# A change to a kernel

A Trainium2 kernel in raw Bass. Each change is traced through the code before it is run; then its result is given, and at the end why.

## The inputs

From the reference program:

~~~python
kernel_name = 'mk_xattn_seq_d2_seqx_r4_6e86c1'
~~~

The reference program's inputs, by name, type and shape:

~~~text
x: float32 [8, 256, 256]
ctx_1024: float32 [8, 256, 256]
mask_Bx1xSxS2_bk0: bool [8, 1, 256, 256]
mask_Bx1xSxS2_bf1: bool [8, 1, 256, 256]
mask_BxSxS2_ik1: int32 [8, 256, 256]
L0_xattn_sWq: float32 [256, 256]
L0_xattn_sbq: float32 [256]
L0_xattn_sWk: float32 [256, 256]
L0_xattn_sbk: float32 [256]
L0_xattn_sWv: float32 [256, 256]
L0_xattn_sbv: float32 [256]
L0_xattn_sWo: float32 [256, 256]
L0_xattn_sbo: float32 [256]
L0_xattn_cWq: float32 [256, 256]
L0_xattn_cbq: float32 [256]
L0_xattn_cWk: float32 [256, 256]
L0_xattn_cbk: float32 [256]
L0_xattn_cWv: float32 [256, 256]
L0_xattn_cbv: float32 [256]
L0_xattn_cWo: float32 [256, 256]
L0_xattn_cbo: float32 [256]
L0_xattn_W1: float32 [256, 1024]
L0_xattn_b1: float32 [1024]
L0_xattn_W2: float32 [1024, 256]
L0_xattn_b2: float32 [256]
L1_xattn_W_Q: float32 [256, 256]
L1_xattn_W_K: float32 [256, 256]
L1_xattn_W_V: float32 [256, 256]
L1_xattn_W_O: float32 [256, 256]
L1_xattn_gamma: float32 [256]
L1_xattn_beta: float32 [256]
~~~

## The kernel

This version passes the check below. Parts that the changes do not touch are left out, as marked.

~~~python
from contextlib import ExitStack
import numpy as np
import concourse.bass as bass
from concourse import mybir
P = 128
BATCH, TOKENS, WIDTH, HEADS, HIDDEN = 8, 256, 256, 16, 1024
HEAD = WIDTH // HEADS
STAGES = 3
UNITS = STAGES * BATCH
HALVES = WIDTH // P
PAIRS = HEADS // 2
PARTS = 3
HALF_ROWS = PARTS * HEAD
STACK_ROWS = 2 * HALF_ROWS
MAX_ROWS = STACK_ROWS + 4
IMG_WRITES = 16 * 2 * PARTS
STACK_READS = 16 * 4
STACK_PARTS = ((0, 2), (2, 5), (5, 8))
GROUPS = 4
SHIFT = 6
WEIGH_AFTER = 5
AT = {
    "pe_turn_sums": 0, "dve_normalise": (0, 1), "pe_turn_ctx": 2, "act_take_ctx": 3, "pe_project_out": 5,
    "dve_residual": 6, "dve_norm": 5, "pool_rstd": 13, "dve_norm_out": (13, 14, 15), "pe_hidden": (10, 10, 11, 12),
    "act_relu": (9, 9, 11, 11), "pe_ffn_out": (13, 13, 14, 14), "dve_ffn_residual": (13, 14), "pe_turn_max": 2,
    "act_max_hi": 1, "dve_max_lo": 2, "act_hand_over": 4, "dve_allow": 12, "pe_count": 3, "dve_masks": (3, 4, 6),
    "pe_q": 4, "dve_take_q": 4, "act_part_q": 5, "pool_lo_q": 8, "pe_k": 6, "act_take_k": 6, "act_part_k": 7,
    "pool_lo_k": 8, "pe_v": 10, "dve_take_v": 10, "act_x_hi": 0, "pool_x_lo": 0,
}
SCALE = HEAD ** -0.5
BIG = 1.0e30
HUGE = 3.0e38
EPS = 1e-5
NEWTON = 3
NEWTON_OPS = 4 * NEWTON
F32 = mybir.dt.float32
F32R = mybir.dt.float32r
BF16 = mybir.dt.bfloat16
U8 = mybir.dt.uint8
I32 = mybir.dt.int32
ALU = mybir.AluOpType
ACT = mybir.ActivationFunctionType
class Unit:
    def __init__(self, n, n_min, p):
        self.n, self.p = n, p
        self.u = n * 2 + p
        self.u_min = 2 * n_min + p
        self.stage = self.u_min // BATCH
        self.valid = 0 <= self.u_min < UNITS
        self.batch = self.u - BATCH * self.stage
def reached(eng, sem, unit, per, count, back=0):
    least = per * (unit.u_min - back) + count
    if unit.u_min - back >= 0 and least > 0:
        eng.wait_ge(sem, unit.u * per + (count - per * back))
def landed(eng, sem, unit, per, back=0):
    if unit.u_min - 2 * back >= 0:
        eng.wait_ge(sem[unit.p], (unit.n - back + 1) * per)
def apart(eng, sem):
    eng.sem_inc(sem, 1)
AHEAD = (2, 1, 0, -1, -2)
def steps(aheads):
    def work(i):
        out = []
        for par in range(2):
            for ahead in aheads:
                u = 2 * i + par + ahead
                has_stage = ahead in (3, 2, -2) and 0 <= u < UNITS
                out.append((u // BATCH if has_stage else 0 <= u < UNITS, u >= 2))
        return out
# ... lines 70 to 75 left out
    return runs
def run_steps(eng, body, before=None, aheads=AHEAD):
    for run, (first, end) in enumerate(steps(aheads)):
        if before and run in before:
            before[run]()
        def two_steps(i):
            for par in range(2):
                def at(ahead):
                    o = par + ahead
                    return Unit(i + o // 2, first + o // 2, o % 2)
                body(*[at(ahead) for ahead in aheads])
# ... lines 87 to 91 left out
def head_of(slot):
    return slot // 2 + (slot % 2) * PAIRS
def build(nc, t):
    ctx = ExitStack()
    with ctx:
        def sb(name, shape, dt=F32):
            return ctx.enter_context(nc.sbuf_tensor(name, shape, dt))
        def sem(name):
            return ctx.enter_context(nc.semaphore(name))
        def sem2(name):
            return [sem(f"{name}{p}") for p in range(2)]
        def two(name, shape, dt=F32):
            return [sb(f"{name}{p}", shape, dt) for p in range(2)]
        w = [{c: sb(f"w{c}{s}", [P, 2, HALVES, WIDTH], F32R) for c in "qkv"} for s in range(STAGES)]
# ... lines 106 to 115 left out
        ident = sb("ident", [P, P])
        ones = sb("ones", [P, P], BF16)
        max_sign = sb("max_sign", [P, HEADS])
        xq = two("xq", [P, HALVES, TOKENS])
        xkv = two("xkv", [P, HALVES, TOKENS])
        xq_parts = sb("xq_parts", [P, 2, HALVES, TOKENS], F32R)
        xkv_parts = sb("xkv_parts", [P, 2, HALVES, TOKENS], F32R)
        raw32 = sb("raw32", [P, 2, HALVES, TOKENS], I32)
        raw_words = raw32[:, :, :, 0:TOKENS // 4]
        raw8 = raw32[:].bitcast(U8)[:, :, :, 0:TOKENS]
        allow = sb("allow", [P, 2, HALVES, TOKENS], BF16)
        some = sb("some", [P, TOKENS], BF16)
        none = sb("none", [P, TOKENS], BF16)
        some_big = sb("some_big", [P, HALVES])
        bias = two("bias", [P, HALVES, TOKENS], BF16)
        ident16 = sb("ident16", [P, P], BF16)
        bias_a = two("bias_a", [P, HALVES, TOKENS], BF16)
        v_a = two("v_a", [P, HALVES, WIDTH])
        qf = sb("qf", [P, HALVES, TOKENS])
        kf = sb("kf", [P, HALVES, TOKENS])
        q_parts = sb("q_parts", [P, 2, HALVES, TOKENS], F32R)
        k_parts = sb("k_parts", [P, 2, HALVES, TOKENS], F32R)
        q_stack = two("q_stack", [P, PAIRS, TOKENS], F32R)
        k_stack = two("k_stack", [P, HEADS, TOKENS], F32R)
        mx = two("mx", [P, HALVES, HEADS])
        m_parts = sb("m_parts", [HEADS, 2, TOKENS], F32R)
        probs = sb("probs", [P, 2, 4, HALVES * TOKENS])
        bias_c = two("bias_c", [P, HALVES * TOKENS], BF16)
        v_c = two("v_c", [P, HALVES, HEADS, 32])
        sums = two("sums", [P, GROUPS, TOKENS])
# ... lines 146 to 156 left out
        def bank(name):
            return ctx.enter_context(nc.psum_tensor(name, [P, 512], F32))
# ... lines 159 to 162 left out
        ps_d = [bank(f"ps_d{i}") for i in range(2)]
        x_wait = nc.dram_tensor("x_wait", [UNITS, WIDTH, TOKENS], F32).ap()
        q_img = nc.dram_tensor("q_img", [2, PARTS, HEAD, PAIRS, HALVES, TOKENS], F32).ap()
        k_img = nc.dram_tensor("k_img", [2, PARTS, HEAD, PAIRS, HALVES, TOKENS], F32).ap()
        m_img = nc.dram_tensor("m_img", [2, 2, 2, PAIRS, TOKENS], F32).ap()
        first_in, signs_in, wo_in = sem("first_in"), sem("signs_in"), sem("wo_in")
        late_in, ffn_in = sem("late_in"), sem("ffn_in")
        w_hi, w_lo_first, w_lo, x_hi, x_lo = sem("w_hi"), sem("w_lo_first"), sem("w_lo"), sem("x_hi"), sem("x_lo")
        const_set, signs_set, k_zeroed = sem("const_set"), sem("signs_set"), sem2("k_zeroed")
        in_ready, mask_ready = sem2("in_ready"), sem2("mask_ready")
        img_written = sem2("img_written")
        stack_ready = [sem2(f"stack_ready_{g}_") for g in range(len(STACK_PARTS))]
        m_written, m_ready = sem2("m_written"), sem2("m_ready")
        res_ready, stored = sem2("res_ready"), sem2("stored")
        count_mm, q_mm, k_mm, v_mm = sem("count_mm"), sem("q_mm"), sem("k_mm"), sem("v_mm")
        m_turned, s_mm, t_mm, pv_mm = sem("m_turned"), sem("s_mm"), sem("t_mm"), sem("pv_mm")
        sums_turned, ctx_turned, o_mm = sem("sums_turned"), sem("ctx_turned"), sem("o_mm")
        hid_mm, ffn_mm = sem("hid_mm"), sem("ffn_mm")
        allow_set, some_set, none_set, big_set = sem("allow_set"), sem("some_set"), sem("none_set"), sem("big_set")
        bias_a_set, bias_set, q_out, v_out = sem("bias_a_set"), sem("bias_set"), sem("q_out"), sem("v_out")
        max_set, m_lo, rcp_set, normed = sem("max_set"), sem("m_lo"), sem("rcp_set"), sem("normed")
        y_set, d_half_done, handed_v = sem("y_set"), sem("d_half_done"), sem("handed_v")
        d_done, ln_stats, ln_aggr, ln_gamma, ln_out = (
            sem("d_done"), sem("ln_stats"), sem("ln_aggr"), sem("ln_gamma"), sem("ln_out"))
        k_out, q_hi, k_hi, m_hi, exp_done = sem("k_out"), sem("q_hi"), sem("k_hi"), sem("m_hi"), sem("exp_done")
        sums_out, ctx_out, handed, relu_done = sem("sums_out"), sem("ctx_out"), sem("handed"), sem("relu_done")
        q_lo, k_lo, rstd_set = sem("q_lo"), sem("k_lo"), sem("rstd_set")
        dve_passed, pool_passed, sp_passed = sem("dve_passed"), sem("pool_passed"), sem("sp_passed")
        guess, seen_set = sem("guess"), sem("seen_set")
        FIRST, LATE = 5, 4 * (STAGES - 1) + 2 + 1 + 2
        def col(stage, which):
            if stage == 2:
                return zero_col
            o = (3 * stage + "qko".index(which)) * HALVES
            return cols[:, o:o + HALVES]
        def landing(s, c):
            i = "qkv".index(c)
            if s == 0:
                return probs[:, 0, i].rearrange("p (t e) -> p t e", t=HALVES)
            if s == 1:
                return w1[:].rearrange("p t (n e) -> p (t n) e", e=WIDTH)[:, HALVES * i:HALVES * (i + 1)]
            return w2[:, HALVES * i:HALVES * (i + 1)]
        def feat(ap):
            return ap.rearrange("(t p) q -> p t q", p=P)
        block = ctx.enter_context(nc.Block())
        @block.sync
        def _(sp):
            sp.dma_start(landing(0, "q"), feat(t["wq0"])).then_inc(first_in, 16)
            sp.dma_start(cols[:], t["cols"]).then_inc(first_in, 16)
            def load(a):
                reached(sp, x_lo, a, 2, 2, back=2)
                apart(sp, sp_passed)
                x_in = t["x"][a.batch] if a.stage == 0 else x_wait[a.u]
                if a.stage > 0:
                    landed(sp, stored, a, 16, back=BATCH // 2)
                    apart(sp, sp_passed)
                if a.stage == 0:
                    for t_ in range(HALVES):
                        sp.dma_start(xq[a.p][:, t_], x_in[t_ * P:(t_ + 1) * P]).then_inc(in_ready[a.p], 16)
                else:
                    sp.dma_start(xq[a.p][:], feat(x_in)).then_inc(in_ready[a.p], 16)
                    sp.dma_start(xkv[a.p][:], feat(t["ctx"][a.batch])).then_inc(in_ready[a.p], 16)
            def load_mask(a):
                reached(sp, allow_set, a, 2, 2, back=1)
                apart(sp, sp_passed)
                raw = raw32 if a.stage == 2 else raw_words
                for o in range(2):
                    sp.dma_start(raw[:, o], t[f"mask{a.stage}"][a.batch, o].rearrange("(t p) q -> p t q", p=P)
                                 ).then_inc(mask_ready[a.p], 16)
            def write_stacks(a):
                for ready in stack_ready:
                    landed(sp, ready, a, STACK_READS, back=1)
                    apart(sp, sp_passed)
                for parts, img, part, places, done in ((q_parts, q_img, 0, (0, 1), q_hi), (q_parts, q_img, 1, (2,), q_lo),
                                                       (k_parts, k_img, 0, (0, 2), k_hi), (k_parts, k_img, 1, (1,), k_lo)):
                    reached(sp, done, a, 1, 1)
                    apart(sp, sp_passed)
                    for c in places:
                        sp.dma_start(img[a.p, c].rearrange("r j t q -> j r (t q)"),
                                     parts[:, part].bitcast(F32).rearrange("p t q -> p (t q)")
                                     ).then_inc(img_written[a.p], 16)
# ... lines 244 to 273 left out
            def load_res(d):
                landed(sp, stored, d, 16, back=1)
                apart(sp, sp_passed)
                x_in = t["x"][d.batch] if d.stage == 0 else x_wait[d.u]
                sp.dma_start(res[d.p][:], feat(x_in)).then_inc(res_ready[d.p], 16)
            def store(d):
                if d.stage == 2:
                    eng_out = t["out"][d.batch].rearrange("(t p) e -> p t e", p=P)
                    sp.wait_ge(ln_out, d.batch + 1)
                    apart(sp, sp_passed)
                    sp.dma_start(eng_out, res[d.p][:]).then_inc(stored[d.p], 16)
                else:
                    reached(sp, d_done, d, 1, 1)
                    apart(sp, sp_passed)
                    sp.dma_start(feat(x_wait[d.u + BATCH]), res[d.p][:]
                                 ).then_inc(stored[d.p], 16)
            def step(a_next, a, b, c, c_before, d):
                if b.valid:
                    read_stacks(b, 1)
# ... lines 293 to 307 left out
            def load_first():
                load(Unit(0, 0, 0))
                load_mask(Unit(0, 0, 0))
                load(Unit(0, 0, 1))
            run_steps(sp, step, {0: load_first}, (3,) + AHEAD)
            for p in range(2):
                sp.wait_ge(stored[p], 16 * UNITS // 2)
        @block.tensor
        def _(pe):
            mm = nc.tensor.matmul
            def count_keys(a):
                reached(pe, allow_set, a, 2, 1)
                reached(pe, some_set, a, 1, 1, back=1)
                reached(pe, big_set, a, 1, 1, back=1)
                reached(pe, normed, a, 2, 2, back=4)
                for k in range(HALVES):
                    mm(ps_d[1][:, 0:TOKENS], ones[:], allow[:, 0, k, :], start=(k == 0), stop=(k == HALVES - 1))
                for q in range(HALVES):
                    for k in range(HALVES):
                        last = mm(ps_d[1][:, TOKENS + 2 * q:TOKENS + 2 * q + 2], allow[:, 0, k, q * P:(q + 1) * P],
                                  ones[:, 0:2], start=(k == 0), stop=(k == HALVES - 1))
                last.then_inc(count_mm, 1)
            passes = [(k, left, right) for left, right in ((0, 0), (0, 1), (1, 0)) for k in range(HALVES)]
            def project(stationary, moving, done):
                for m in range(HALVES):
                    for i, (k, left, right) in enumerate(passes):
                        last = mm(ps_a[:, m * TOKENS:(m + 1) * TOKENS], stationary[:, left, k, m * P:(m + 1) * P],
                                  moving[:, right, k, :], start=(i == 0), stop=(i == len(passes) - 1))
                last.then_inc(done, 1)
            def project_q(a):
                if a.u_min == 0:
                    pe.wait_ge(w_lo_first, 1)
                reached(pe, x_lo, a, 2, 2)
                reached(pe, v_out, a, 1, 1, back=1)
                reached(pe, m_lo, a, 1, 1, back=2)
                project(w[a.stage]["q"], xq_parts, q_mm)
            def project_k(a):
                if a.u_min == 0:
                    pe.wait_ge(w_lo_first, 2)
                reached(pe, q_out, a, 2, 2)
                project(w[a.stage]["k"], xkv_parts if a.stage else xq_parts, k_mm)
            def project_v(a):
                if a.u_min == 0:
                    pe.wait_ge(w_lo_first, 3)
                reached(pe, k_out, a, 2, 2)
                project(xkv_parts if a.stage else xq_parts, w[a.stage]["v"], v_mm)
            def scores(b, slot):
                for g, (first, _) in enumerate(STACK_PARTS):
                    if slot == 2 * first:
                        landed(pe, stack_ready[g], b, STACK_READS)
                reached(pe, max_set, b, 2 * HEADS, 2 * slot - 2)
                if slot < 2:
                    reached(pe, max_set, b, 2 * HEADS, 2 * HEADS + 2 * slot - 2, back=1)
                for q in range(HALVES):
                    last = mm(ps_s[slot % 2][:, q * TOKENS:(q + 1) * TOKENS],
                              q_stack[b.p][0:STACK_ROWS, slot // 2, q * P:(q + 1) * P],
                              k_stack[b.p][0:STACK_ROWS, head_of(slot), :], start=True, stop=True)
                last.then_inc(s_mm, 1)
            def turn_max(c):
                if c.u_min == 0:
                    pe.wait_ge(signs_in, 32)
                reached(pe, max_set, c, 2 * HEADS, 2 * HEADS)
                reached(pe, v_out, c, 1, 1)
                if c.u_min + 1 < UNITS:
                    reached(pe, v_out, c, 1, 2)
                for q in range(HALVES):
                    last = nc.tensor.transpose(ps_a[0:HEADS, q * P:(q + 1) * P], mx[c.p][:, q, :], ident[:])
                last.then_inc(m_turned, 1)
            def scores_less_max(c, slot):
                if slot == 0:
# ... lines 378 to 385 left out
                for k in range(HALVES):
                    last = mm(ps_t[slot % 2][:, k * TOKENS:(k + 1) * TOKENS],
                              k_stack[c.p][0:MAX_ROWS, head_of(slot), k * P:(k + 1) * P],
                              q_stack[c.p][0:MAX_ROWS, slot // 2, :], start=False, stop=(k == HALVES - 1),
                              skip_group_check=True)
                last.then_inc(t_mm, 1)
            def weigh_values(c, g):
                reached(pe, exp_done, c, HEADS, 4 * g + 4)
                if g == 0:
                    reached(pe, handed, c, 2, 2)
                if g % 2 == 0:
                    reached(pe, sums_out, c, 2, g // 2)
                for k in range(HALVES):
                    for j in range(4):
                        last = mm(ps_o[32 * j:32 * j + 32, (g % 2) * TOKENS:(g % 2 + 1) * TOKENS],
                                  v_c[c.p][:, k, 4 * g + j, :], probs[:, g % 2, j, k * TOKENS:(k + 1) * TOKENS],
                                  start=(k == 0), stop=(k == HALVES - 1), tile_position=(0, 32 * j))
                last.then_inc(pv_mm, 1)
            def turn_sums(d):
                reached(pe, sums_out, d, 2, 2)
                reached(pe, d_done, d, 1, 1, back=1)
                for q in range(HALVES):
                    for g in range(GROUPS):
                        last = nc.tensor.transpose(ps_d[q][:, g * P:(g + 1) * P],
                                                   sums[d.p][:, g, q * P:(q + 1) * P], ident[:])
                last.then_inc(sums_turned, 1)
            def turn_ctx(d):
                reached(pe, normed, d, 2, 2)
                for f in range(HALVES):
                    for q in range(HALVES):
                        last = nc.tensor.transpose(ps_d[0][:, f * TOKENS + q * P:f * TOKENS + (q + 1) * P],
                                                   ctx_tok[:, q, f * P:(f + 1) * P], ident[:])
                last.then_inc(ctx_turned, 1)
            def project_out(d):
                reached(pe, ctx_out, d, 1, 1)
                if d.u_min + 4 < UNITS:
                    reached(pe, some_set, d, 1, 5)
                    reached(pe, big_set, d, 1, 5)
                w_out = wo[d.stage]
                if d.stage < 2:
                    for m in range(HALVES):
                        for k in range(HALVES):
                            last = mm(ps_d[1][:, m * TOKENS:(m + 1) * TOKENS], w_out[:, k, m * P:(m + 1) * P],
                                      ctx_feat[:, k, :], start=(k == 0), stop=(k == HALVES - 1))
                else:
                    landed(pe, res_ready, d, 16)
                    for m in range(HALVES):
                        for k in range(HALVES):
                            mm(ps_d[1][:, m * WIDTH:(m + 1) * WIDTH], ctx_feat[:, k, m * P:(m + 1) * P],
                               w_out[:, k, :], start=(k == 0), stop=False, skip_group_check=True)
                        for k in range(HALVES):
                            last = mm(ps_d[1][:, m * WIDTH + k * P:m * WIDTH + (k + 1) * P],
                                      res[d.p][:, k, m * P:(m + 1) * P], ident[:], start=False,
                                      stop=(k == HALVES - 1), skip_group_check=True)
                last.then_inc(o_mm, 1)
            def hidden(d, m2):
                if m2 == 0 and d.u_min == BATCH:
# ... lines 443 to 447 left out
                for m in range(2):
                    for k in range(HALVES):
                        o = (2 * m2 + m) * P
                        last = mm(ps_d[m2 % 2][:, m * TOKENS:(m + 1) * TOKENS], w1[:, k, o:o + P],
                                  res[d.p][:, k, :], start=(k == 0), stop=(k == HALVES - 1))
                last.then_inc(hid_mm, 1)
            def ffn_out(d, piece):
                m, part = divmod(piece, 2)
                if piece == 0:
                    pe.wait_ge(relu_done, (d.batch + 1) * 8)
                for k in range(4 * part, 4 * part + 4):
                    last = mm(ps_d[m][:, 0:TOKENS], w2[:, k, m * P:(m + 1) * P],
                              hid[:, k, :], start=(k == 0), stop=(k == HIDDEN // P - 1))
                if part == 1:
                    last.then_inc(ffn_mm, 1)
            def step(a, b, c, c_before, d):
                for k in range(HEADS):
                    if d.valid and k == AT["pe_turn_sums"]:
                        turn_sums(d)
                    if c.valid and k == AT["pe_turn_max"]:
                        turn_max(c)
                    if a.valid and k == AT["pe_count"]:
                        count_keys(a)
                    if a.valid and k == AT["pe_q"]:
                        project_q(a)
                    if a.valid and k == AT["pe_k"]:
                        project_k(a)
                    if a.valid and k == AT["pe_v"]:
                        project_v(a)
                    if b.valid:
                        scores(b, k)
                    if k < SHIFT and c_before.valid:
# ... lines 480 to 498 left out
            def all_of_late():
                pe.wait_ge(late_in, 16 * LATE)
                pe.wait_ge(w_lo, 3 * (STAGES - 1))
# ... lines 502 to 504 left out
        def _(dve):
            nc.vector.memset(zero_col[:], 0.0).then_inc(const_set, 1)
            nc.vector.memset(ones[:], 1.0).then_inc(const_set, 1)
            for p in range(2):
                nc.vector.memset(v_c[p][:, :, :, HEAD:32], 1.0).then_inc(const_set, 1)
            nc.vector.memset(k_stack[0][0:STACK_ROWS].bitcast(F32), 0.0).then_inc(k_zeroed[0], 1)
            dve.wait_ge(signs_in, 32)
            nc.vector.tensor_copy(ident16[:], ident[:]).then_inc(signs_set, 1)
            dve.wait_ge(const_set, 4)
            def set_allow(a):
                landed(dve, mask_ready, a, 32)
                reached(dve, count_mm, a, 1, 1, back=1)
                reached(dve, bias_a_set, a, 1, 1, back=1)
                reached(dve, bias_set, a, 2, 2, back=1)
                raw, blocked = (raw32, 1.0) if a.stage == 2 else (raw8, 0.0)
                for o in range(2):
                    nc.vector.tensor_scalar(allow[:, o], raw[:, o], blocked, None,
                                            ALU.not_equal).then_inc(allow_set, 1)
            def set_some(a):
                reached(dve, count_mm, a, 1, 1)
                reached(dve, q_out, a, 2, 2, back=1)
                reached(dve, bias_a_set, a, 1, 1, back=1)
                nc.vector.tensor_scalar(some[:], ps_d[1][:, 0:TOKENS], 1.0, None, ALU.min).then_inc(some_set, 1)
                nc.vector.tensor_scalar(
                    some_big[:], ps_d[1][:, TOKENS:TOKENS + 4].rearrange("p (q two) -> p q two", two=2)[:, :, 0],
                    1.0, BIG, ALU.min, ALU.mult).then_inc(big_set, 1)
            def set_bias(a):
                reached(dve, some_set, a, 1, 1)
                nc.vector.tensor_scalar(none[:], some[:], -1.0, 1.0, ALU.mult, ALU.add).then_inc(none_set, 1)
                reached(dve, big_set, a, 1, 1)
                reached(dve, allow_set, a, 2, 2)
                reached(dve, max_set, a, 2 * HEADS, 2 * HEADS, back=2)
                for q in range(HALVES):
                    nc.vector.tensor_scalar(bias[a.p][:, q], allow[:, 1, q], some_big[:, q:q + 1],
                                            some_big[:, q:q + 1], ALU.mult, ALU.subtract).then_inc(bias_set, 1)
            def set_bias_a(a):
                reached(dve, none_set, a, 1, 1)
                reached(dve, handed, a, 2, 2, back=2)
                nc.vector.tensor_tensor(bias_a[a.p][:], allow[:, 0], none[:, None, :].broadcast_to([P, HALVES, TOKENS]),
                                        ALU.max).then_inc(seen_set, 1)
                reached(dve, seen_set, a, 1, 1)
                nc.vector.tensor_scalar(bias_a[a.p][:], bias_a[a.p][:], BIG, -BIG, ALU.mult, ALU.add
                                        ).then_inc(bias_a_set, 1)
            def take_q(a):
                reached(dve, q_mm, a, 1, 1)
                reached(dve, q_lo, a, 1, 1, back=1)
                for m in range(HALVES):
                    nc.vector.scalar_tensor_tensor(out=qf[:, m], in0=ps_a[:, m * TOKENS:(m + 1) * TOKENS],
                                                   scalar=col(a.stage, "q")[:, m:m + 1], in1=some[:],
                                                   op0=ALU.add, op1=ALU.mult).then_inc(q_out, 1)
            def take_v(a):
                reached(dve, v_mm, a, 1, 1)
                reached(dve, handed, a, 2, 2, back=2)
                values = ps_a[:].rearrange("p (m e) -> p m e", m=HALVES)
                if a.stage == 2:
                    nc.vector.tensor_copy(v_a[a.p][:], values).then_inc(v_out, 1)
                else:
                    nc.vector.tensor_tensor(v_a[a.p][:], values,
                                            bv[:, a.stage:a.stage + 1, :].broadcast_to([P, HALVES, WIDTH]),
                                            ALU.add).then_inc(v_out, 1)
            def row_max(b, slot):
                reached(dve, s_mm, b, HEADS, slot + 1)
                if slot == 0:
                    reached(dve, bias_set, b, 2, 2)
                    reached(dve, m_turned, b, 1, 1, back=2)
                h = head_of(slot)
                apart(dve, dve_passed)
                for q in range(HALVES):
                    at = ps_s[slot % 2][:, q * TOKENS:(q + 1) * TOKENS]
                    nc.vector.tensor_tensor_reduce(at, at, bias[b.p][:, q], 1.0, -HUGE, ALU.add, ALU.max,
                                                   mx[b.p][:, q, h:h + 1]).then_inc(max_set, 1)
            def max_lo(c):
                reached(dve, m_hi, c, 1, 1)
                nc.vector.tensor_tensor(m_parts[:, 1], ps_a[0:HEADS, 0:TOKENS], m_parts[:, 0].bitcast(F32),
                                        ALU.subtract).then_inc(m_lo, 1)
            def normalise(d, q):
                reached(dve, sums_turned, d, 1, 1)
                reached(dve, normed, d, 2, 2, back=1)
                nc.vector.reciprocal(rcp[:, q], ps_d[q][:].rearrange("p (s c) -> p s c", c=32)[:, :, HEAD]
                                     ).then_inc(rcp_set, 1)
                reached(dve, ctx_turned, d, 1, 1, back=1)
                reached(dve, rcp_set, d, 2, q + 1)
                of = ps_d[q][:].rearrange("p (j t c) -> p j t c", t=2, c=32)
                to = ctx_tok[:, q].rearrange("p (t j r) -> p j t r", t=2, r=HEAD)
                by = rcp[:, q].rearrange("p (j t) -> p j t", t=2)
                nc.vector.tensor_tensor(to, of[:, :, :, 0:HEAD], by[:, :, :, None].broadcast_to([P, PAIRS, 2, HEAD]),
                                        ALU.mult).then_inc(normed, 1)
            def residual(d):
                reached(dve, o_mm, d, 1, 1)
                landed(dve, res_ready, d, 16)
                for m in range(HALVES):
                    out = nc.vector.scalar_tensor_tensor(out=res[d.p][:, m], in0=ps_d[1][:, m * TOKENS:(m + 1) * TOKENS],
                                                         scalar=col(d.stage, "o")[:, m:m + 1], in1=res[d.p][:, m],
                                                         op0=ALU.add, op1=ALU.add)
                    if d.stage == 1:
                        out.then_inc(y_set, 1)
                    else:
                        out.then_inc(d_done if m == HALVES - 1 else d_half_done, 1)
            def ffn_residual(d, m):
                dve.wait_ge(ffn_mm, d.batch * 2 + (m + 1))
                if m == 0:
                    dve.wait_ge(y_set, (d.batch + 1) * 2)
                out = nc.vector.scalar_tensor_tensor(out=res[d.p][:, m], in0=ps_d[m][:, 0:TOKENS],
                                                     scalar=b2[:, m:m + 1], in1=res[d.p][:, m],
                                                     op0=ALU.add, op1=ALU.add)
                out.then_inc(d_done if m == HALVES - 1 else d_half_done, 1)
            def norm(d):
                reached(dve, o_mm, d, 1, 1)
                for m in range(HALVES):
                    nc.vector.bn_stats(stats[:, m], ps_d[1][:, m * WIDTH:(m + 1) * WIDTH]).then_inc(ln_stats, 1)
                for m in range(HALVES):
                    dve.wait_ge(ln_stats, d.batch * 2 + (m + 1))
                    apart(dve, dve_passed)
                    nc.vector.bn_aggr(aggr[:, m], stats[:, m]).then_inc(ln_aggr, 1)
                dve.wait_ge(ln_aggr, (d.batch + 1) * 2)
                nc.vector.tensor_scalar(var_eps[:], aggr[:, :, 1], EPS, None, ALU.add).then_inc(guess, 1)
                dve.wait_ge(guess, d.batch * 3 + 1)
                nc.vector.tensor_scalar(guess_bits[:], var_eps[:].bitcast(I32), 1, None,
                                        ALU.logical_shift_right).then_inc(guess, 1)
                dve.wait_ge(guess, d.batch * 3 + 2)
                nc.vector.tensor_scalar(rstd[:, 0].bitcast(I32), guess_bits[:], -1.0, float(0x5F3759DF),
                                        ALU.mult, ALU.add).then_inc(guess, 1)
            def norm_out(d, part):
                dve.wait_ge(rstd_set, (d.batch + 1) * NEWTON_OPS)
                if part == 0:
                    landed(dve, res_ready, d, 16)
                    for m in range(HALVES):
                        out = nc.vector.tensor_scalar(res[d.p][:, m], ps_d[1][:, m * WIDTH:(m + 1) * WIDTH],
                                                      aggr[:, m, 0:1], rstd[:, NEWTON % 2, m:m + 1],
                                                      ALU.subtract, ALU.mult)
                        out.then_inc(d_done if m == HALVES - 1 else d_half_done, 1)
                elif part == 1:
                    reached(dve, d_done, d, 1, 1)
                    reached(dve, d_half_done, d, 1, 1)
                    nc.vector.tensor_tensor(res[d.p][:], res[d.p][:],
                                            gamma[:, None, :].broadcast_to([P, HALVES, WIDTH]),
                                            ALU.mult).then_inc(ln_gamma, 1)
                else:
                    dve.wait_ge(ln_gamma, d.batch + 1)
                    nc.vector.tensor_tensor(res[d.p][:], res[d.p][:],
                                            beta[:, None, :].broadcast_to([P, HALVES, WIDTH]),
                                            ALU.add).then_inc(ln_out, 1)
            def first_allow():
                set_allow(Unit(0, 0, 0))
                for i, c in enumerate("qkv"):
                    dve.wait_ge(w_hi, i + 1)
                    nc.vector.tensor_tensor(w[0][c][:, 1], landing(0, c), w[0][c][:, 0].bitcast(F32), ALU.subtract
                                            ).then_inc(w_lo_first, 1)
            def step(a_next, a, b, c, c_before, d):
                for k in range(HEADS):
                    for q in range(HALVES):
                        if d.valid and k == AT["dve_normalise"][q]:
                            normalise(d, q)
                    if a_next.valid and k == AT["dve_allow"]:
                        set_allow(a_next)
                    if c.valid and k == AT["dve_max_lo"]:
                        max_lo(c)
                    for part, set_part in enumerate((set_some, set_bias, set_bias_a)):
                        if a.valid and k == AT["dve_masks"][part]:
                            set_part(a)
                    if a.valid and k == AT["dve_take_q"]:
                        take_q(a)
                    if a.valid and k == AT["dve_take_v"]:
                        take_v(a)
                    if b.valid:
                        row_max(b, k)
                    if d.valid and d.stage < 2 and k == AT["dve_residual"]:
                        residual(d)
                    if d.valid and d.stage == 2 and k == AT["dve_norm"]:
                        norm(d)
                    for part in range(3):
                        if d.valid and d.stage == 2 and k == AT["dve_norm_out"][part]:
                            norm_out(d, part)
                    for m in range(HALVES):
                        if d.valid and d.stage == 1 and k == AT["dve_ffn_residual"][m]:
# ... lines 680 to 683 left out
        def _(act):
            def take_k(a):
                reached(act, k_mm, a, 1, 1)
                reached(act, k_lo, a, 1, 1, back=1)
                for m in range(HALVES):
                    nc.scalar.activation(kf[:, m], ps_a[:, m * TOKENS:(m + 1) * TOKENS], ACT.Identity,
                                         bias=col(a.stage, "k")[:, m:m + 1]).then_inc(k_out, 1)
            def written_before(a):
                if a.u_min >= 1:
                    before = Unit(a.n - (1 - a.p), (a.u_min - 1) // 2, 1 - a.p)
                    landed(act, img_written, before, IMG_WRITES)
            def split_x(a):
                landed(act, in_ready, a, 32)
                reached(act, v_mm, a, 1, 1, back=1)
                if a.stage == 0:
                    nc.scalar.copy(xq_parts[:, 0], xq[a.p][:]).then_inc(x_hi, 2)
                else:
                    for x, parts in ((xq, xq_parts), (xkv, xkv_parts)):
                        nc.scalar.copy(parts[:, 0], x[a.p][:]).then_inc(x_hi, 1)
            def part_q(a):
                reached(act, q_out, a, 2, 2)
                written_before(a)
                nc.scalar.copy(q_parts[:, 0], qf[:]).then_inc(q_hi, 1)
            def part_k(a):
                reached(act, k_out, a, 2, 2)
                nc.scalar.copy(k_parts[:, 0], kf[:]).then_inc(k_hi, 1)
            def max_hi(c):
                reached(act, m_turned, c, 1, 1)
                if c.u_min >= 1:
                    before = Unit(c.n - (1 - c.p), (c.u_min - 1) // 2, 1 - c.p)
                    landed(act, m_written, before, 32)
                nc.scalar.copy(m_parts[:, 0], ps_a[0:HEADS, 0:TOKENS]).then_inc(m_hi, 1)
            def hand_over(c):
# ... lines 717 to 727 left out
                reached(act, t_mm, c, HEADS, HEADS, back=2)
                nc.scalar.copy(bias_c[c.p][:], bias_a[c.p][:].rearrange("p t q -> p (t q)")).then_inc(handed, 1)
            def exp(c, slot):
                reached(act, t_mm, c, HEADS, slot + 1)
                if slot in (0, 4):
                    reached(act, pv_mm, c, GROUPS, GROUPS - 1 + slot // 4, back=1)
                elif slot % 4 == 0:
                    reached(act, pv_mm, c, GROUPS, slot // 4 - 1)
                nc.scalar.activation(probs[:, slot // 4 % 2, slot % 4], ps_t[slot % 2][:], ACT.Exp,
                                     scale=SCALE).then_inc(exp_done, 1)
            def take_sums(c, half):
                reached(act, pv_mm, c, GROUPS, 2 * half + 2)
                if half == 0:
                    reached(act, sums_turned, c, 1, 1, back=2)
                nc.scalar.copy(sums[c.p][:, 2 * half:2 * half + 2],
                               ps_o[:].rearrange("p (g q) -> p g q", g=2)).then_inc(sums_out, 1)
            def take_ctx(d):
                reached(act, ctx_turned, d, 1, 1)
                reached(act, o_mm, d, 1, 1, back=1)
                nc.scalar.copy(ctx_feat, ps_d[0][:].rearrange("p (t q) -> p t q", t=HALVES)).then_inc(ctx_out, 1)
            def relu(d, m2):
                act.wait_ge(hid_mm, d.batch * 4 + (m2 + 1))
                for m in range(2):
                    nc.scalar.activation(hid[:, 2 * m2 + m], ps_d[m2 % 2][:, m * TOKENS:(m + 1) * TOKENS], ACT.Relu,
                                         bias=b1[:, 2 * m2 + m:2 * m2 + m + 1]).then_inc(relu_done, 1)
            def step(a, b, c, c_before, d):
                for k in range(HEADS):
# ... lines 755 to 785 left out
            for c in "kv":
                act.dma_start(landing(0, c), feat(t[f"w{c}0"])).then_inc(first_in, 16)
            act.dma_start(bv[:, 0, :], t["bv0"].broadcast_to([P, WIDTH])).then_inc(first_in, 16)
            act.dma_start(wo[0][:], feat(t["wo0"])).then_inc(wo_in, 16)
            act.wait_ge(const_set, 4)
# ... lines 791 to 793 left out
            def set_signs():
                act.wait_ge(signs_in, 32)
                for p in range(2):
                    nc.scalar.copy(k_stack[p][STACK_ROWS:P], max_sign[STACK_ROWS:P, :, None].broadcast_to(
                        [P - STACK_ROWS, HEADS, TOKENS])).then_inc(signs_set, 1)
            def split_late():
                act.wait_ge(late_in, 16 * LATE)
                for s in range(1, STAGES):
                    for c in "qkv":
                        nc.scalar.copy(w[s][c][:, 0], landing(s, c)).then_inc(w_hi, 1)
            def load_ffn():
                act.wait_ge(w_lo, 3 * (STAGES - 1))
                for to, name in ((w1, "w1"), (w2, "w2")):
                    act.dma_start(to[:], feat(t[name])).then_inc(ffn_in, 16)
            run_steps(act, step, {3: split_late, 4: load_ffn})
        @block.gpsimd
        def _(pool):
            def lo_x(a):
                for i, (x, parts) in enumerate(((xq, xq_parts), (xkv, xkv_parts))[0:1 if a.stage == 0 else 2]):
                    reached(pool, x_hi, a, 2, 2 if a.stage == 0 else i + 1)
                    nc.gpsimd.tensor_tensor(parts[:, 1], x[a.p][:], parts[:, 0].bitcast(F32), ALU.subtract
                                            ).then_inc(x_lo, 2 if a.stage == 0 else 1)
            def lo_q(a):
                reached(pool, q_hi, a, 1, 1)
                nc.gpsimd.tensor_tensor(q_parts[:, 1], qf[:], q_parts[:, 0].bitcast(F32), ALU.subtract
                                        ).then_inc(q_lo, 1)
            def lo_k(a):
                reached(pool, k_hi, a, 1, 1)
                nc.gpsimd.tensor_tensor(k_parts[:, 1], kf[:], k_parts[:, 0].bitcast(F32), ALU.subtract
                                        ).then_inc(k_lo, 1)
            def rstd_of(d):
                pool.wait_ge(guess, (d.batch + 1) * 3)
                for i in range(NEWTON):
                    now, new = rstd[:, i % 2], rstd[:, (i + 1) % 2]
                    done = d.batch * NEWTON_OPS + 4 * i
                    nc.gpsimd.tensor_tensor(newton[:, 0], now, now, ALU.mult).then_inc(rstd_set, 1)
                    pool.wait_ge(rstd_set, done + 1)
                    nc.gpsimd.tensor_tensor(newton[:, 1], newton[:, 0], var_eps[:], ALU.mult).then_inc(rstd_set, 1)
                    pool.wait_ge(rstd_set, done + 2)
                    apart(pool, pool_passed)
                    nc.gpsimd.tensor_scalar(newton[:, 2], newton[:, 1], -0.5, 1.5, ALU.mult, ALU.add
                                            ).then_inc(rstd_set, 1)
                    pool.wait_ge(rstd_set, done + 3)
                    nc.gpsimd.tensor_tensor(new, newton[:, 2], now, ALU.mult).then_inc(rstd_set, 1)
                    pool.wait_ge(rstd_set, done + 4)
            def step(a, b, c, c_before, d):
                for k in range(HEADS):
                    if a.valid and k == AT["pool_x_lo"]:
                        lo_x(a)
                    if a.valid and k == AT["pool_lo_q"]:
                        lo_q(a)
                    if a.valid and k == AT["pool_lo_k"]:
                        lo_k(a)
                    if d.valid and d.stage == 2 and k == AT["pool_rstd"]:
                        rstd_of(d)
            nc.gpsimd.memset(k_stack[1][0:STACK_ROWS].bitcast(F32), 0.0).then_inc(k_zeroed[1], 1)
            def split_late():
                for i in range(3 * (STAGES - 1)):
                    s, c = 1 + i // 3, "qkv"[i % 3]
                    part = w[s][c]
                    pool.wait_ge(w_hi, 3 + i + 1)
                    nc.gpsimd.tensor_tensor(part[:, 1], landing(s, c), part[:, 0].bitcast(F32), ALU.subtract
                                            ).then_inc(w_lo, 1)
            def load_late():
                for s in range(1, STAGES):
                    for c in "qkvo":
                        to = wo[s][:] if c == "o" else landing(s, c)
                        nc.gpsimd.dma_start(to, feat(t[f"w{c}{s}"])).then_inc(late_in, 16)
                nc.gpsimd.dma_start(bv[:, 1, :], t["bv1"].broadcast_to([P, WIDTH])).then_inc(late_in, 16)
                for to, name in ((b1, "b1"), (b2, "b2")):
                    nc.gpsimd.dma_start(to[:], t[name]).then_inc(late_in, 16)
                for to, name in ((gamma, "gamma"), (beta, "beta")):
                    nc.gpsimd.dma_start(to[:], t[name].broadcast_to([P, WIDTH])).then_inc(late_in, 16)
            run_steps(pool, step, {2: load_late, 3: split_late})
_OUT = ("out", (BATCH, TOKENS, WIDTH))
def kernel(**inputs):
# ... lines 870 to 872 left out
    def columns(v):
        return v.reshape(-1, P).T
    def both(mask):
        return np.stack([np.swapaxes(mask, 1, 2), mask], axis=1)
    def words(mask):
        return np.ascontiguousarray(mask).view(np.int32)
# ... lines 879 to 901 left out
    for name, v in ins.items():
        v = np.ascontiguousarray(v)
        arrays[f"in_{name}"] = v
        tensors[name] = nc.dram_tensor(f"in_{name}", v.shape, mybir.dt.from_np(v.dtype), kind="ExternalInput").ap()
    tensors["out"] = nc.dram_tensor("out", _OUT[1], F32, kind="ExternalOutput").ap()
# ... lines 907 to 909 left out
~~~

## The check

Each version is built for the chip and then run in the instruction-level simulator with its race detector on. The run must end, and the outputs must be finite and agree with the reference within bounds. A version can fail by a data race, a semaphore race, a deadlock, NaN or inf, wrong values, a read of memory that it has not written, or a refusal by the build. The simulator fills memory that was never written with NaN and refuses most reads of bytes that still belong to an earlier tile.

## Change 1, to the kernel above

~~~diff
--- before.py
+++ after.py
@@ -23,12 +23,13 @@
     "pe_turn_sums": 0, "dve_normalise": (0, 1), "pe_turn_ctx": 2, "act_take_ctx": 3, "pe_project_out": 5,
     "dve_residual": 6, "dve_norm": 5, "pool_rstd": 13, "dve_norm_out": (13, 14, 15), "pe_hidden": (10, 10, 11, 12),
     "act_relu": (9, 9, 11, 11), "pe_ffn_out": (13, 13, 14, 14), "dve_ffn_residual": (13, 14), "pe_turn_max": 2,
-    "act_max_hi": 1, "dve_max_lo": 2, "act_hand_over": 4, "dve_allow": 12, "pe_count": 3, "dve_masks": (3, 4, 6),
+    "act_max_hi": 1, "dve_max_lo": 2, "act_hand_over": 4, "dve_keys": 12, "dve_bias": 1, "pe_count": 2, "dve_some": 2, "dve_bias_a": 6,
     "pe_q": 4, "dve_take_q": 4, "act_part_q": 5, "pool_lo_q": 8, "pe_k": 6, "act_take_k": 6, "act_part_k": 7,
     "pool_lo_k": 8, "pe_v": 10, "dve_take_v": 10, "act_x_hi": 0, "pool_x_lo": 0,
 }
 SCALE = HEAD ** -0.5
-BIG = 1.0e30
+BIG = 2.0 ** 100
+ALL_BLOCKED = -TOKENS * BIG
 HUGE = 3.0e38
 EPS = 1e-5
 NEWTON = 3
@@ -123,10 +124,8 @@
         raw32 = sb("raw32", [P, 2, HALVES, TOKENS], I32)
         raw_words = raw32[:, :, :, 0:TOKENS // 4]
         raw8 = raw32[:].bitcast(U8)[:, :, :, 0:TOKENS]
-        allow = sb("allow", [P, 2, HALVES, TOKENS], BF16)
+        keys = sb("keys", [P, HALVES, TOKENS], BF16)
         some = sb("some", [P, TOKENS], BF16)
-        none = sb("none", [P, TOKENS], BF16)
-        some_big = sb("some_big", [P, HALVES])
         bias = two("bias", [P, HALVES, TOKENS], BF16)
         ident16 = sb("ident16", [P, P], BF16)
         bias_a = two("bias_a", [P, HALVES, TOKENS], BF16)
@@ -178,7 +177,7 @@
         m_turned, s_mm, t_mm, pv_mm = sem("m_turned"), sem("s_mm"), sem("t_mm"), sem("pv_mm")
         sums_turned, ctx_turned, o_mm = sem("sums_turned"), sem("ctx_turned"), sem("o_mm")
         hid_mm, ffn_mm = sem("hid_mm"), sem("ffn_mm")
-        allow_set, some_set, none_set, big_set = sem("allow_set"), sem("some_set"), sem("none_set"), sem("big_set")
+        keys_set, some_set = sem("keys_set"), sem("some_set")
         bias_a_set, bias_set, q_out, v_out = sem("bias_a_set"), sem("bias_set"), sem("q_out"), sem("v_out")
         max_set, m_lo, rcp_set, normed = sem("max_set"), sem("m_lo"), sem("rcp_set"), sem("normed")
         y_set, d_half_done, handed_v = sem("y_set"), sem("d_half_done"), sem("handed_v")
@@ -188,7 +187,7 @@
         sums_out, ctx_out, handed, relu_done = sem("sums_out"), sem("ctx_out"), sem("handed"), sem("relu_done")
         q_lo, k_lo, rstd_set = sem("q_lo"), sem("k_lo"), sem("rstd_set")
         dve_passed, pool_passed, sp_passed = sem("dve_passed"), sem("pool_passed"), sem("sp_passed")
-        guess, seen_set = sem("guess"), sem("seen_set")
+        guess = sem("guess")
         FIRST, LATE = 5, 4 * (STAGES - 1) + 2 + 1 + 2
         def col(stage, which):
             if stage == 2:
@@ -223,7 +222,9 @@
                     sp.dma_start(xq[a.p][:], feat(x_in)).then_inc(in_ready[a.p], 16)
                     sp.dma_start(xkv[a.p][:], feat(t["ctx"][a.batch])).then_inc(in_ready[a.p], 16)
             def load_mask(a):
-                reached(sp, allow_set, a, 2, 2, back=1)
+                reached(sp, keys_set, a, 1, 1, back=1)
+                apart(sp, sp_passed)
+                reached(sp, bias_set, a, 1, 1, back=1)
                 apart(sp, sp_passed)
                 raw = raw32 if a.stage == 2 else raw_words
                 for o in range(2):
@@ -315,17 +316,12 @@
         @block.tensor
         def _(pe):
             mm = nc.tensor.matmul
-            def count_keys(a):
-                reached(pe, allow_set, a, 2, 1)
+            def count_blocked(a):
+                reached(pe, keys_set, a, 1, 1)
                 reached(pe, some_set, a, 1, 1, back=1)
-                reached(pe, big_set, a, 1, 1, back=1)
                 reached(pe, normed, a, 2, 2, back=4)
                 for k in range(HALVES):
-                    mm(ps_d[1][:, 0:TOKENS], ones[:], allow[:, 0, k, :], start=(k == 0), stop=(k == HALVES - 1))
-                for q in range(HALVES):
-                    for k in range(HALVES):
-                        last = mm(ps_d[1][:, TOKENS + 2 * q:TOKENS + 2 * q + 2], allow[:, 0, k, q * P:(q + 1) * P],
-                                  ones[:, 0:2], start=(k == 0), stop=(k == HALVES - 1))
+                    last = mm(ps_d[1][:, 0:TOKENS], ones[:], keys[:, k, :], start=(k == 0), stop=(k == HALVES - 1))
                 last.then_inc(count_mm, 1)
             passes = [(k, left, right) for left, right in ((0, 0), (0, 1), (1, 0)) for k in range(HALVES)]
             def project(stationary, moving, done):
@@ -420,7 +416,6 @@
                 reached(pe, ctx_out, d, 1, 1)
                 if d.u_min + 4 < UNITS:
                     reached(pe, some_set, d, 1, 5)
-                    reached(pe, big_set, d, 1, 5)
                 w_out = wo[d.stage]
                 if d.stage < 2:
                     for m in range(HALVES):
@@ -467,7 +462,7 @@
                     if c.valid and k == AT["pe_turn_max"]:
                         turn_max(c)
                     if a.valid and k == AT["pe_count"]:
-                        count_keys(a)
+                        count_blocked(a)
                     if a.valid and k == AT["pe_q"]:
                         project_q(a)
                     if a.valid and k == AT["pe_k"]:
@@ -511,40 +506,26 @@
             dve.wait_ge(signs_in, 32)
             nc.vector.tensor_copy(ident16[:], ident[:]).then_inc(signs_set, 1)
             dve.wait_ge(const_set, 4)
-            def set_allow(a):
+            def blocked_bias(out, a, o):
+                raw, blocked = (raw32, 1.0) if a.stage == 2 else (raw8, 0.0)
+                return nc.vector.tensor_scalar(out, raw[:, o], blocked, -BIG, ALU.is_equal, ALU.mult)
+            def set_keys(a):
                 landed(dve, mask_ready, a, 32)
                 reached(dve, count_mm, a, 1, 1, back=1)
                 reached(dve, bias_a_set, a, 1, 1, back=1)
-                reached(dve, bias_set, a, 2, 2, back=1)
-                raw, blocked = (raw32, 1.0) if a.stage == 2 else (raw8, 0.0)
-                for o in range(2):
-                    nc.vector.tensor_scalar(allow[:, o], raw[:, o], blocked, None,
-                                            ALU.not_equal).then_inc(allow_set, 1)
+                blocked_bias(keys[:], a, 0).then_inc(keys_set, 1)
+            def set_bias(a):
+                reached(dve, max_set, a, 2 * HEADS, 2 * HEADS, back=2)
+                blocked_bias(bias[a.p][:], a, 1).then_inc(bias_set, 1)
             def set_some(a):
                 reached(dve, count_mm, a, 1, 1)
                 reached(dve, q_out, a, 2, 2, back=1)
-                reached(dve, bias_a_set, a, 1, 1, back=1)
-                nc.vector.tensor_scalar(some[:], ps_d[1][:, 0:TOKENS], 1.0, None, ALU.min).then_inc(some_set, 1)
-                nc.vector.tensor_scalar(
-                    some_big[:], ps_d[1][:, TOKENS:TOKENS + 4].rearrange("p (q two) -> p q two", two=2)[:, :, 0],
-                    1.0, BIG, ALU.min, ALU.mult).then_inc(big_set, 1)
-            def set_bias(a):
-                reached(dve, some_set, a, 1, 1)
-                nc.vector.tensor_scalar(none[:], some[:], -1.0, 1.0, ALU.mult, ALU.add).then_inc(none_set, 1)
-                reached(dve, big_set, a, 1, 1)
-                reached(dve, allow_set, a, 2, 2)
-                reached(dve, max_set, a, 2 * HEADS, 2 * HEADS, back=2)
-                for q in range(HALVES):
-                    nc.vector.tensor_scalar(bias[a.p][:, q], allow[:, 1, q], some_big[:, q:q + 1],
-                                            some_big[:, q:q + 1], ALU.mult, ALU.subtract).then_inc(bias_set, 1)
+                nc.vector.tensor_scalar(some[:], ps_d[1][:, 0:TOKENS], ALL_BLOCKED, None, ALU.not_equal
+                                        ).then_inc(some_set, 1)
             def set_bias_a(a):
-                reached(dve, none_set, a, 1, 1)
+                reached(dve, keys_set, a, 1, 1)
                 reached(dve, handed, a, 2, 2, back=2)
-                nc.vector.tensor_tensor(bias_a[a.p][:], allow[:, 0], none[:, None, :].broadcast_to([P, HALVES, TOKENS]),
-                                        ALU.max).then_inc(seen_set, 1)
-                reached(dve, seen_set, a, 1, 1)
-                nc.vector.tensor_scalar(bias_a[a.p][:], bias_a[a.p][:], BIG, -BIG, ALU.mult, ALU.add
-                                        ).then_inc(bias_a_set, 1)
+                nc.vector.tensor_copy(bias_a[a.p][:], keys[:]).then_inc(bias_a_set, 1)
             def take_q(a):
                 reached(dve, q_mm, a, 1, 1)
                 reached(dve, q_lo, a, 1, 1, back=1)
@@ -565,7 +546,7 @@
             def row_max(b, slot):
                 reached(dve, s_mm, b, HEADS, slot + 1)
                 if slot == 0:
-                    reached(dve, bias_set, b, 2, 2)
+                    reached(dve, bias_set, b, 1, 1)
                     reached(dve, m_turned, b, 1, 1, back=2)
                 h = head_of(slot)
                 apart(dve, dve_passed)
@@ -645,7 +626,7 @@
                                             beta[:, None, :].broadcast_to([P, HALVES, WIDTH]),
                                             ALU.add).then_inc(ln_out, 1)
             def first_allow():
-                set_allow(Unit(0, 0, 0))
+                set_keys(Unit(0, 0, 0))
                 for i, c in enumerate("qkv"):
                     dve.wait_ge(w_hi, i + 1)
                     nc.vector.tensor_tensor(w[0][c][:, 1], landing(0, c), w[0][c][:, 0].bitcast(F32), ALU.subtract
@@ -655,13 +636,16 @@
                     for q in range(HALVES):
                         if d.valid and k == AT["dve_normalise"][q]:
                             normalise(d, q)
-                    if a_next.valid and k == AT["dve_allow"]:
-                        set_allow(a_next)
+                    if a_next.valid and k == AT["dve_keys"]:
+                        set_keys(a_next)
                     if c.valid and k == AT["dve_max_lo"]:
                         max_lo(c)
-                    for part, set_part in enumerate((set_some, set_bias, set_bias_a)):
-                        if a.valid and k == AT["dve_masks"][part]:
-                            set_part(a)
+                    if a.valid and k == AT["dve_bias"]:
+                        set_bias(a)
+                    if a.valid and k == AT["dve_some"]:
+                        set_some(a)
+                    if a.valid and k == AT["dve_bias_a"]:
+                        set_bias_a(a)
                     if a.valid and k == AT["dve_take_q"]:
                         take_q(a)
                     if a.valid and k == AT["dve_take_v"]:
~~~

### Trace

1. The hunks, in order.
- AT: `pe_count` 3→2. `dve_masks` (3,4,6) is split into `dve_bias` 1, `dve_some` 2, `dve_bias_a` 6. `dve_allow` becomes `dve_keys` 12.
- Constants: BIG = 2^100, ALL_BLOCKED = -256·2^100.
- Buffers: `allow`, `none`, `some_big` go; `keys` [P,2,256] BF16 comes.
- Semaphores: `allow_set`, `none_set`, `big_set`, `seen_set` go; `keys_set` comes. `bias_set` now rises 1 per unit.
- `load_mask`: waits on `keys_set` and `bias_set` of the unit before.
- `count_blocked`: two matmuls into `ps_d[1][:, 0:256]`.
- `project_out`: loses its `big_set` wait.
- DVE: `set_keys`, `set_bias`, `set_some`, `set_bias_a` are rewritten; `row_max` waits for `bias_set` count 1; `first_allow` and `step` follow.

2. Values. Can a query with every key blocked still come out right? `keys` is -2^100 or -0.0, exact in BF16. The count sums multiples of 2^100 up to 2^108, exact in fp32, and `ALL_BLOCKED` is -2^108. So `some` is 0 exactly for fully blocked queries. `take_q` multiplies by `some`, so q = 0. The biased scores are then all -2^100, the maximum is -2^100, its high part is exact and its low part is 0. The key-side bias -2^100 and the subtracted maximum cancel to 0, giving uniform weights as before. Partly blocked rows give exp of about -3e29, which is 0. The middle of `scores_less_max` is left out; the printed tail is consistent with this.

3. Mask sense and shapes. The old form was `not_equal` blocked = allowed; the new form is `is_equal` blocked, times -BIG. `raw[:, o]` is [P,2,256] in both dtypes, and `keys[:]` and `bias[a.p][:]` match it. `ones` (BF16 [P,P]) with `keys[:, k, :]` (BF16 [P,256]) writes 256 fp32 columns, half a bank. All operands are legal, and SBUF use shrinks.

4. Raw mask lifetime. `set_bias(a)` now reads `raw[:, 1]` at k=1 of step a, after `set_keys(a)` at k=12 of the step before. Could the next mask land in between? `load_mask(a+1)` has `reached(sp, bias_set, a, 1, 1, back=1)`, so it waits for bias_set ≥ a+1. For unit 0, `first_allow` waits mask_ready[0] ≥ 32, which covers both halves, and the later read is on the same engine after that wait. For unit 1 the load needs keys_set ≥ 1 and bias_set ≥ 1. For unit 23 it needs 23 of each. Ordered.

5. Deadlock through that wait. bias_set for unit a is raised at DVE k=1. Its own wait is max_set ≥ 32(u-1), met by rows of units up to a-2, from the previous step. DVE k=0 needs `sums_turned` and s_mm slot 0, whose stack reads belong to earlier work. The middle of SP's `step` and `read_stacks` are left out; no printed line makes those depend on the next mask. No cycle is visible.

6. `keys` reuse. The writer waits for count_mm ≥ u (PE read) and bias_a_set ≥ u (DVE copy). The readers wait for keys_set ≥ u+1: PE in `count_blocked`, DVE in `set_bias_a`. Both directions are closed.

7. `bias` and `bias_a` reuse. `bias[a.p]` was last read by unit a-2's `row_max`; `reached(dve, max_set, a, 2 * HEADS, 2 * HEADS, back=2)` covers it. `row_max(b, 0)` waits for bias_set ≥ u_b+1, which fits one increment per unit. `bias_a` keeps its `handed` wait and still raises `bias_a_set` once. The waiting lines of `hand_over` are partly left out.

8. Bank `ps_d[1]` with the count moved to k=2. For a=4, d=0, `turn_sums(0)` writes it at k=0 and `normalise(0,1)` reads it at k=1. `count_blocked(4)` waits for normed ≥ 2 (4·2 + 2 - 8). `set_some(4)` waits for count_mm ≥ 5. `project_out(0)` at k=5 waits for some_set ≥ 5 before overwriting. The only remaining reader of the count is `set_some`, so dropping the `big_set` wait loses nothing. For a<4 there is no d. The bank is ordered.

9. Progress at k=2. PE issues `turn_max(c)`, then the count, then scores(b,2). DVE issues `max_lo(c)`, then `set_some(a)`, then `row_max(b,2)`. scores(b,2) waits for only 2 max_set increments of b, from slot 0. This proceeds.

10. Waits lost with the removed blocks. The old `set_bias`, at k=4, opened with `reached(dve, some_set, a, 1, 1)`, and the masks were called before `take_q` in the same k. That was DVE's own wait on `some` before `take_q` used it. The new `set_bias` has only the `max_set` wait, and the new `set_bias_a` waits on `keys_set` and `handed`. In printed code `some_set` is now awaited only by PE: `back=1` in `count_blocked`, and count 5 in `project_out`.

11. Does anything else order `set_some(a)`'s write before `take_q(a)`'s read `in1=some[:]`? `take_q` waits for q_mm(a) and q_lo(a-1). `project_q(a)` waits for x_lo(a), v_out(a-1) and m_lo(a-2). x_lo comes from Pool. v_out(a-1) is from the previous step. m_lo(a-2) is raised by `max_lo(c)` at k=2, issued before `set_some`. PE's earlier count waits for some_set(a-1), not a. PE's `project_out` wait for some_set(a) is at k=5, after `project_q` at k=4.

12. Could the rows between them help? DVE `row_max(b,3)` waits for s_mm of slot 3. scores(b,3) waited for max_set count 2·3-2 = 4, that is slots 0 and 1. Those were issued at DVE k=0 and k=1, before `set_some`. `row_max(b,2)`, the first after it, is first awaited by scores(b,4), which PE issues after `project_q(a)`. So even a chain through later increments does not reach back. On unit 0, b is invalid and no row lies between: `set_some(0)` at k=2, `take_q(0)` at k=4, with only q_mm ≥ 1 between.

13. Does queue order settle it? The Trainium skill's VectorE page says the pipeline drain does not make a same-engine read-after-write safe, and that one intervening op or a semaphore removes the staleness measured. Unit 0 has neither. The kernel waits on its own DVE semaphores for such pairs elsewhere: `rcp_set` before the multiply in `normalise`, `guess` between the three steps that raise it in `norm`, and `seen_set` in the removed code. The reverse hazard on `some` is still closed by `reached(dve, q_out, a, 2, 2, back=1)`. Only write then read is open.

14. Weighing. Values, mask loads, `keys`, both biases and bank `ps_d[1]` are ordered or exact. The open pair is DVE's write of `some` in `set_some` and DVE's read of it in `take_q`, present from unit 0 on every schedule. The race detector is expected to report it as an unordered SBUF access before any output is compared. The remaining doubt is whether the detector credits same-engine order here.

Verdict before the run: it fails with a data race (chance of passing: 10 in 100).

### Result

The version failed with a data race.

~~~text
RaceCondition: Single-core race (core 0)
READ(some) without proper synchronization with prior op WRITE(some) which is DVE instruction #12, but this READ is only synchronized with DVE instructions through #8.
Prior Instruction I-6548 : DVE TensorScalarPtr wait:S[count_mm]>=1 out=[dt.bfloat16@some_set:[[256, 128], [1, 256]]] in=[dt.float32@ps_d1_set:[[512, 128], [1, 256]], -324518553658426730000000000000000] op0=AluOpType.not_equal reverse0=False op1=AluOpType.bypass reverse1=False apply_transpose=False is_tensor_scalar_addr=False is_scalar_tensor_tensor=False is_tensor_tensor_scan=False negate_second_output=False  update:S[some_set]++1
Current Instruction I-6550 : DVE TensorScalarPtr wait:S[q_mm]>=1 out=[dt.float32@qf_set:[[512, 128], [1, 256]]] in=[dt.float32@ps_a_set:[[512, 128], [1, 256]], dt.float32@cols_set:[[12, 128], [1, 1]], dt.bfloat16@some_set:[[256, 128], [1, 256]]] op0=AluOpType.add reverse0=False op1=AluOpType.mult reverse1=False apply_transpose=False is_tensor_scalar_addr=False is_scalar_tensor_tensor=True is_tensor_tensor_scan=False negate_second_output=False  update:S[q_out]++1
~~~

## Trying a fix

Step 10 found the lost wait. Of the message, I-6548 is `set_some`'s write of `some` (DVE instruction #12, `some_set`), and I-6550 is `take_q`'s read, synchronized with DVE only through #8. `take_q` must itself wait for `some_set`.

~~~diff
--- before.py
+++ after.py
@@ -528,4 +528,5 @@
                 nc.vector.tensor_copy(bias_a[a.p][:], keys[:]).then_inc(bias_a_set, 1)
             def take_q(a):
+                reached(dve, some_set, a, 1, 1)
                 reached(dve, q_mm, a, 1, 1)
                 reached(dve, q_lo, a, 1, 1, back=1)
~~~

The wait counts u+1 increments of `some_set`, one per unit, so the read follows the write of its own unit. `set_some` is issued at k=2 and `take_q` at k=4 on one engine, so no cycle arises. The next increment needs the next `count_mm` and cannot disturb the count. The other new pairs, `keys`, `bias` and the raw mask, have printed waits, and so has the writer of `bias_a`. Doubt remains over left-out lines and values not yet compared. Chance of passing: 88 in 100.

The patched version passed the check.

The pass confirms that DVE's wait on `some_set` orders the read after the write in the simulator; the patched version was not run on a chip. The patch cures the fault and keeps all of the change. It restores, at the same k=4, DVE's wait for its own write. The same wait at the end of `set_some` would also do, but would hold `row_max(b, 2)` and `row_max(b, 3)` too.

## Why change 1 failed

The rule, from the Trainium skill's VectorE page: the drain does not make a same-engine read-after-write safe. Before the change, the first line of `set_bias`, reached at k=4 ahead of `take_q`, held DVE for its own write. PE's q projection may follow the write in time, but nothing requires it to, so harm on a chip is possible, not shown.

The trace in hindsight. The verdict was right. Steps 10 and 11 decided it, and they hold but for one omission. Recounted: five memsets, the `ident16` copy and `set_keys` are DVE #1 to #7, the three subtractions of `first_allow` are #8 to #10, `set_bias(0)` is #11 and `set_some(0)` is #12. Step 11 leaves out `pe.wait_ge(w_lo_first, 1)`, which `project_q` has in unit 0; that wait reaches only #8, so the conclusion stands. Steps 2, 5 and 7 rested partly on left-out lines of `scores_less_max`, `read_stacks`, `step` and `hand_over`; the patched version leaves those parts alone, so its pass supports them in the simulator. The failing run settles the doubt in step 14: the detector does not credit same-engine order here.

To carry over. When a rewrite removes or moves a DVE block, list each wait it held on DVE's own semaphores, and check that every later DVE reader of the buffer whose write it covered still has a wait reaching that write, directly or through another engine.
